# A change to a kernel

A Trainium2 kernel in raw Bass. Each change is traced through the code before it is run; then its result is given, and at the end why.

## The inputs

The reference program's inputs, by name, type and shape:

~~~text
L0_attn_x: float32 [8, 1024, 256]
L0_attn_W_in: float32 [768, 256]
L0_attn_W_out: float32 [256, 256]
L0_ffn_routing_W: float32 [8, 256]
L0_ffn_expert_bias: float32 [8]
L0_ffn_sW1: float32 [256, 128]
L0_ffn_sb1: float32 [128]
L0_ffn_sW2: float32 [128, 256]
L0_ffn_sb2: float32 [256]
L0_ffn_rW1: float32 [8, 256, 128]
L0_ffn_rb1: float32 [8, 128]
L0_ffn_rW2: float32 [8, 128, 256]
L0_ffn_rb2: float32 [8, 256]
L0_c: float32 [8, 256]
L0_wmod: float32 [256, 1536]
~~~

## The kernel

This version passes the check below. Parts that the changes do not touch are left out, as marked.

~~~python
import concourse.bass as bass
from concourse import mybir
from contextlib import ExitStack
import numpy as np
B, S, D = 8, 1024, 256
P = 128
KD = D // P
H, DH = 16, 16
E = 8
NE = E + 1
HID = 4 * D // E
CT = 512
NT = CT // P
CB = S // CT
NC = B * CB
ORDER = 6
ND = ORDER - 1
CLIP = 1.0 - 1e-6
# ... lines 19 to 25 stand in the diff
    tail = np.flip(np.cumsum(np.flip(alpha)))
    beta = np.concatenate([np.zeros(1, np.float32), tail[1:].astype(np.float32), np.zeros(ORDER - 1, np.float32)])
    beta = (beta / beta.sum()).astype(np.float32)
# ... lines 29 to 45 left out
    for (n, half), (g, r) in ROWS.items():
# ... lines 47 to 53 left out
        for half in range(KD):
# ... lines 55 to 65 left out
def build(nc, x_d, w_in_d, w_out_d, rout_d, ebias_d, sw1_d, sb1_d, sw2_d, sb2_d,
# ... lines 67 to 70 left out
    AX = mybir.AxisListType
    EPS_LN, EPS_DEN = 1e-5, 1e-7
    ctx = ExitStack()
    with ctx:
        def sb(name, shape, dt=f32):
            return ctx.enter_context(nc.sbuf_tensor(name, shape, dt))
        def sem(name):
            return ctx.enter_context(nc.semaphore(name))
# ... lines 79 to 84 left out
        ident = cv["ident"]
        before = cv["before"].unsqueeze(1).to_broadcast([P, NT, E * E])
        after = cv["after"].unsqueeze(1).to_broadcast([P, NT, E * E])
        PC = ("-half", "half", "one", "eps", "1/D") + tuple(range(15, 0, -2))
        pool_c = sb("pool_c", [P, len(PC)])
        cfsel = sb("cfsel", [SPL // 2, E, P], bf16)
        winH = sb("winH", [P, KD, 3 * D], f32r)
# ... lines 92 to 98 stand in the diff
        r2 = sb("r2", [SPL, D], f32r)
        mods = sb("mods", [P, 4, KD, B])
        gates = sb("gates", [P, 2, D])
        gate_rows = nc.dram_tensor("gate_rows", [B, 2 * D], f32).ap()
        bqkv = sb("bqkv", [P, 6, B])
# ... lines 104 to 114 stand in the diff
        n2L = sb("n2L", [P, 2, KD, CT], f32r)
        NF = 18
        feat = sb("feat", [P, NF, KD, CT])
        K0, K1, Q0, Q1, V0, KS, KT3, KA, KT5, QSQ, QT3, QA, QT5, W = range(14)
        attn = feat[:, W + 1]
        gated = feat[:, W + 3].rearrange("p h (t d) -> p h t d", t=2)
        carry = sb("carry", [P, ND, KD])
        zero = sb("zero", [P, 1])
        prod = sb("prod", [P, CT])
# ... lines 124 to 133 stand in the diff
        cfR = sb("cfR", [SPL, CT], f32r)
# ... lines 135 to 140 stand in the diff
        def tmp(n):
            v = flat[:, used[0]:used[0] + n]
            used[0] += n
            return v
        win_rows = tmp(6 * D).rearrange("p (m d) -> p m d", m=6)
        winT = tmp(KD * 3 * D).rearrange("p (k e) -> p k e", k=KD)
        wout_rows = tmp(2 * D).rearrange("p (m d) -> p m d", m=2)
# ... lines 148 to 153 stand in the diff
        rt_rows = tmp(D)
        rtF = tmp(KD * E).rearrange("p (k e) -> p k e", k=KD)
        b1_rows = tmp(HID)
        b1T = tmp(NE)
        eb = tmp(1)
        r2f, r2h, r2l = tmp(D), tmp(D), tmp(D)
        gsign, gneg, gabs, gfull = tmp(2 * D), tmp(2 * D), tmp(2 * D), tmp(2 * D)
        assert used[0] <= NF * KD * CT
        tr = [ctx.enter_context(nc.psum_tensor(f"tr{k}", [P, CT], f32)) for k in range(2)]
        ring = [ctx.enter_context(nc.psum_tensor(f"ring{k}", [P, CT], f32)) for k in range(2)]
        cfb = ctx.enter_context(nc.psum_tensor("cfb", [P, CT], f32))
        misc = ctx.enter_context(nc.psum_tensor("misc", [P, CT], f32))
        acc = [ctx.enter_context(nc.psum_tensor(f"acc{k}", [P, 2, D], f32)) for k in range(2)]
        in_win, in_wout, in_small, in_const, in_wmod, in_w1, in_w2, in_r2, in_gates = (
# ... lines 168 to 170 left out
        s_hi, s_mods, s_modps, s_gps, s_g1, s_g2 = (sem(f"setup_{n}") for n in (
# ... lines 172 to 174 left out
        with nc.Block() as block:
            @block.sync
            def _(sp):
# ... lines 178 to 188 left out
                sp.wait_ge(s_g2, 1)
                sp.dma_start(gate_rows, gfull[0:B, :]).then_inc(in_gates, 16)
                sp.wait_ge(in_gates, 16)
# ... lines 192 to 198 left out
                nc.gpsimd.memset(logT[:, :], 0.0).then_inc(s_pow, 1)
                pool.wait_ge(s_pow, len(PC) + 3)
            @block.scalar
# ... lines 202 to 209 stand in the diff
                        act.dma_start(r2f[r + copy * E:r + (copy + 1) * E, :], rb2_d).then_inc(in_r2, 16)
                    act.dma_start(r2f[r + 3 * E:r + 3 * E + 1, :],
# ... lines 212 to 214 left out
                for m in range(6):
                    act.wait_ge(s_tr, 2 + m)
                    for k in range(KD):
                        last = nc.scalar.activation(winT[:, k, m * P:(m + 1) * P], ring[m % 2][:, k * P:(k + 1) * P],
                                                    ACT.Copy, scale=0.25 if m < 4 else 1.0)
                    last.then_inc(s_winT, 1)
                act.wait_ge(s_winT, 6)
                nc.scalar.activation(winH[:, :, :], winT, ACT.Copy).then_inc(s_hi, 1)
                for m in range(2):
                    act.wait_ge(s_tr, 8 + m)
                    for k in range(KD):
                        last = nc.scalar.activation(wo[:, k, m * P:(m + 1) * P], ring[m % 2][:, k * P:(k + 1) * P],
                                                    ACT.Copy)
# ... lines 228 to 233 stand in the diff
                dve.wait_ge(s_tr, 1)
                nc.vector.tensor_copy(scT, tr[0][:, 0:KD * B].rearrange("p (k b) -> p k b", k=KD)).then_inc(s_scT, 1)
                nc.vector.tensor_copy(rtF, tr[0][:, 64:64 + KD * E].rearrange("p (k e) -> p k e", k=KD)).then_inc(s_rtT, 1)
                nc.vector.tensor_copy(b1T, tr[0][:, 128:128 + NE]).then_inc(s_b1T, 1)
# ... lines 238 to 240 left out
                nc.vector.tensor_tensor(rtL[:, :, :], rtF, rtH[:, :, :].bitcast(f32), ALU.subtract).then_inc(s_rtT, 1)
                dve.wait_ge(s_modps, 1)
                mp = misc[:, 0:4 * KD * B].rearrange("p (v k b) -> p v k b", v=4, k=KD)
                for v in range(4):
                    last = nc.vector.tensor_scalar(mods[:, v], mp[:, v], float(v % 2), None, ALU.add)
# ... lines 246 to 268 left out
                nc.vector.tensor_tensor(r2l[0:SPL, :], r2f[0:SPL, :], r2[:, :].bitcast(f32), ALU.subtract).then_inc(s_r2, 1)
                nc.vector.tensor_scalar(r2h[0:SPL, :], r2[:, :].bitcast(f32), cv["rowmask"][0:SPL, 0:1], None,
                                        ALU.mult).then_inc(s_r2, 1)
                dve.wait_ge(s_r2, 3)
# ... lines 273 to 280 stand in the diff
                pe.wait_ge(in_small, 5 * 16)
                pe.wait_ge(s_silu, 1)
                for k in range(KD):
                    nc.tensor.transpose(tr[0][:, k * B:(k + 1) * B], silu_c[0:B, k * P:(k + 1) * P], ident[0:B, 0:B])
                    nc.tensor.transpose(tr[0][:, 64 + k * E:64 + (k + 1) * E], rt_rows[0:E, k * P:(k + 1) * P],
                                        ident[0:E, 0:E])
                nc.tensor.transpose(tr[0][:, 128:128 + NE], b1_rows[0:NE, :], ident[0:NE, 0:NE]).then_inc(s_tr, 1)
                pe.wait_ge(in_win, 16)
                for m in range(6):
                    if m >= 2:
                        pe.wait_ge(s_winT, m - 1)
                    for k in range(KD):
                        last = nc.tensor.transpose(ring[m % 2][:, k * P:(k + 1) * P], win_rows[:, m, k * P:(k + 1) * P],
# ... lines 294 to 296 left out
                for m in range(2):
                    pe.wait_ge(s_winT, 5 + m)
                    for k in range(KD):
                        last = nc.tensor.transpose(ring[m % 2][:, k * P:(k + 1) * P], wout_rows[:, m, k * P:(k + 1) * P],
# ... lines 301 to 304 left out
                for v, col in enumerate((0, 1, 3, 4)):
                    for ch in range(KD):
                        o = (v * KD + ch) * B
                        for k in range(KD):
                            last = nc.tensor.matmul(misc[:, o:o + B], wmod[:, k, col * D + ch * P:col * D + (ch + 1) * P],
# ... lines 310 to 312 left out
                for k in range(KD):
                    last = nc.tensor.matmul(acc[0][0:B], scT[:, k], gcols[:, k], start=(k == 0), stop=(k == KD - 1))
# ... lines 315 to 323 left out
                for e in range(NE):
                    for k in range(KD):
                        nc.tensor.matmul(misc[:, 192 + e * B:192 + (e + 1) * B], w1f[:, e, k], mods[:, 2, k],
                                         start=(k == 0), stop=(k == KD - 1))
                for k in range(KD):
# ... lines 329 to 335 stand in the diff
        rstd_ready = [sem(f"rstd{n}_ready") for n in range(2)]
        norm_ready = [sem(f"normalised{n}") for n in range(2)]
        transposed = [sem(f"transposed{n}") for n in range(2)]
        high_ready = [sem(f"high{n}_ready") for n in range(2)]
        low_ready = [sem(f"low{n}_ready") for n in range(2)]
        ring_filled, ring_copied = sem("ring_filled"), sem("ring_copied")
# ... lines 342 to 357 left out
        gated_ready = sem("gated")
        x1_ready = sem("x1_ready")
        logits_ready, logT_ready, log_tok = sem("logits"), sem("logits_copied"), sem("logits_by_token")
        log_parts = sem("logit_parts")
        exp_ready, inv2_ready = sem("exp_ready"), sem("inverse_of_2_plus_u")
        score_steps, rank_steps = sem("score_steps"), sem("rank_steps")
# ... lines 364 to 372 stand in the diff
        o_v = out_d.rearrange("b (c t p) d -> b c p t d", c=CB, p=P)
        ALL = dict(norm=True, qkv=True, attn=True, second=True, ffn=True)
        def some(*names):
            return {k: k in names for k in ALL}
        FIRST = [(0, 0, some("norm", "qkv", "attn")), (0, 1, some("norm", "qkv", "attn", "second"))]
        LAST = [(B - 1, 0, some("qkv", "attn", "second", "ffn")), (B - 1, 1, some("attn", "second", "ffn")),
# ... lines 379 to 381 left out
        def number(i, p):
            return CB * i + p
        def later(i, p, n):
            return i + (p + n) // CB, (p + n) % CB
        def ring_of(i, p, st):
            names = [u for u in RING if st["ffn" if u[0] == "e" else "qkv"]]
            if st["ffn"]:
# ... lines 389 to 391 left out
                bank = n % 2 if isinstance(i, int) else p % 2
# ... lines 393 to 395 left out
        HALVES = ["k0", "k1", "q0", "q1", "v0", "v1"]
        CHUNK0 = {u: (k, k % 2) for k, u in enumerate(HALVES)}
# ... lines 398 to 407 stand in the diff
            return gates[:, which:which + 1].to_broadcast([P, 2, D])
        def f(n):
            return feat[:, n]
# ... lines 411 to 448 stand in the diff
        def _(pool):
            g = nc.gpsimd
            def k_(what, n):
                at = PC.index(what)
                return pool_c[:, at:at + 1].to_broadcast([P, n])
            def inv_std(n, i, p):
                c = number(i, p)
                pool.wait_ge(stats_ready[n], c + 1)
                ge(pool, norm_ready[n], c)
                m0, m1, s0, s1 = (stats[:, n, :, k] for k in (1, 4, 2, 5))
                t = lambda k: ms[:, n, k]
                g.tensor_tensor(t(0), m0, m1, ALU.add).then_inc(mv_steps[n], 1)
# ... lines 461 to 467 stand in the diff
                g.tensor_tensor(t(6), t(4), t(4), ALU.mult).then_inc(mv_steps[n], 1)
                g.tensor_tensor(t(7), t(5), k_("eps", NT), ALU.add).then_inc(mv_steps[n], 1)
# ... lines 470 to 476 stand in the diff
                g.tensor_tensor(f(W), f(W), f(W + 1), ALU.add).then_inc(added, 1)
                pool.wait_ge(products, ND * c + 4)
# ... lines 479 to 481 left out
            def scores(i, p):
                c = number(i, p)
                n = [0]
                def then(ins):
                    n[0] += 1
                    ins.then_inc(score_steps, 1)
                    pool.wait_ge(score_steps, NSCORE * c + n[0])
# ... lines 489 to 500 left out
                then(g.tensor_tensor(r(AC), r(SP), k_("half", NT * E), ALU.pow))
# ... lines 502 to 512 left out
                def copy(out, in_):
                    ones = k_("one", NT * out.shape[2]).rearrange("p (t e) -> p t e", t=NT)
                    then(g.tensor_tensor(out, in_, ones, ALU.mult))
# ... lines 516 to 530 left out
            def step(i, p, st):
                if st["second"]:
                    inv_std(1, *later(i, p, -1))
                if st["norm"]:
                    inv_std(0, *later(i, p, 2))
                if st["second"]:
                    scores(*later(i, p, -1))
                if st["attn"]:
                    add_orders(i, p)
                if st["second"]:
                    split_weights(*later(i, p, -1))
                if st["ffn"]:
                    add_residual(*later(i, p, -2))
# ... lines 544 to 547 left out
            with pool.Fori(1, B - 1) as i:
                for p in range(CB):
                    step(i, p, ALL)
            for i, p, st in LAST:
                step(i, p, st)
# ... lines 553 to 558 stand in the diff
                    act.wait_ge(transposed[n], 2 * c + k + 1)
                    out = n1H[:, k] if n == 0 else n2H[:, p, k]
                    a.activation(out, tr[k][:, :], ACT.Copy,
                                 scale=col(mods[:, 2 * n + 1, k], i)).then_inc(high_ready[n], 1)
            def copy_qkv(i, p, use, half):
# ... lines 564 to 568 left out
                a.activation(feat[:, (K0 + p, Q0 + p, V0)[m // 2], m % 2], ring[bank][:, :], ACT.Identity,
                             bias=col(bqkv[:, (2, 3, 0, 1, 4, 5)[m]], i)).then_inc(ring_copied, 1)
            def square(i, p, q, which):
# ... lines 572 to 579 left out
                else:
                    act.wait_ge(squares, 6 * c + 3 * q + 1)
                    a.activation(f((qa, qb)[which - 1]), f(s), ACT.Square,
                                 bias=cv["biases"][:, which - 1:which]).then_inc(squares, 1)
            def scale_even(i, p):
                c = number(i, p)
                act.wait_ge(squares, 6 * c + 6)
                act.wait_ge(odd_ready, 4 * c + 3)
                a.activation(f(QSQ), f(QSQ), ACT.Copy, scale=GAMMA[1], bias=-0.5 * GAMMA[1]).then_inc(even_scaled, 1)
                a.activation(f(QA), f(QA), ACT.Copy, scale=GAMMA[3], bias=-0.125 * GAMMA[3]).then_inc(even_scaled, 1)
            def row_biases(i, use):
                act.wait_ge(ring_copied, use["e0"][0])
                a.activation(b1row[:, :], b1[:, i] if isinstance(i, int) else b1[:, bass.ds(i, 1)].rearrange("p a e -> p (a e)"),
                             ACT.Copy).then_inc(b1_row, 1)
            def hidden(i, p, use, e):
                at, bank = use[f"e{e}"]
                act.wait_ge(ring_filled, at + 1)
                if e == 0 and p == 0:
# ... lines 598 to 603 stand in the diff
                ge(act, log_tok, c)
                a.activation(logT[0:E, :], misc[0:E, :], ACT.Identity, bias=col(blog, i)).then_inc(logT_ready, 1)
            def exps(i, p):
# ... lines 607 to 609 left out
                a.activation(route[:, U], route[:, NEG], ACT.Exp).then_inc(exp_ready, 1)
            def combine_rows(i, p):
                c = number(i, p)
                act.wait_ge(split_T, c + 1)
                a.activation(cfB[:, :], misc[0:SPL // 2, :], ACT.Copy).then_inc(cf_ready, 1)
                a.activation(cfR[:, :], misc[0:SPL, :], ACT.Copy).then_inc(cf_ready, 1)
# ... lines 616 to 625 stand in the diff
                if ffn and exp[1] == 0:
# ... lines 627 to 659 stand in the diff
                for which in range(3):
                    square(0, 0, q, which)
            for i, p, st in FIRST:
                step(i, p, st)
# ... lines 664 to 666 left out
            for i, p, st in LAST:
                step(i, p, st)
        @block.vector
        def _(dve):
            v = nc.vector
            def token_stats(n, i, p):
# ... lines 673 to 694 stand in the diff
                    dve.wait_ge(high_ready[n], 2 * c + k + 1)
                    hi = n1H[:, k] if n == 0 else n2H[:, p, k]
                    out = n1L[:, k] if n == 0 else n2L[:, p, k]
                    v.scalar_tensor_tensor(out=out, in0=tr[k][:, :], scalar=col(mods[:, 2 * n + 1, k], i),
                                           in1=hi.bitcast(f32), op0=ALU.mult, op1=ALU.subtract).then_inc(low_ready[n], 1)
            def clip(i, p, use, q):
                dve.wait_ge(ring_copied, use[("k1", "q1")[q]][0] + 1)
                x = (K0, Q0)[q] + p
                v.tensor_scalar(f(x), f(x), CLIP, -CLIP, ALU.min, ALU.max).then_inc(clipped, 1)
            def odd(i, p, q):
                c = number(i, p)
                x, s, t3, t5 = ((K0 + p, KS, KT3, KT5), (Q0 + p, QSQ, QT3, QT5))[q]
                dve.wait_ge(squares, 6 * c + 3 * q + 3)
                if q == 0:
                    ge(dve, summed, 2 * c)
                v.scalar_tensor_tensor(out=f(t3), in0=f(s), scalar=-0.75, in1=f(x),
                                       op0=ALU.add, op1=ALU.mult).then_inc(odd_ready, 1)
                v.scalar_tensor_tensor(out=f(t5), in0=f(t5), scalar=-0.078125, in1=f(x),
                                       op0=ALU.add, op1=ALU.mult).then_inc(odd_ready, 1)
# ... lines 714 to 728 left out
            def prefix(i, p, j):
                c = number(i, p)
                n = ORDERS[j]
                dve.wait_ge(weighted, ND * c + j + 1)
                if p:
                    dve.wait_ge(carried, i + 1)
                for h in range(KD):
                    last = v.tensor_tensor_scan(feat[:, W + n, h], zero[:, 0:1].to_broadcast([P, CT]), feat[:, W + n, h],
                                                carry[:, n, h:h + 1] if p else 0.0, ALU.add, ALU.add)
                last.then_inc(scanned, 1)
# ... lines 739 to 742 left out
            def order_product(i, p, n):
                c = number(i, p)
                w = f(W + n)
                if n == 0:
                    dve.wait_ge(scanned, ND * c + ND)
                    if p == 0:
                        dve.wait_ge(carried, i + 1)
                if n in (1, 3):
                    dve.wait_ge(even_scaled, 2 * c + (n + 1) // 2)
                    v.tensor_tensor(w, w, f(QSQ if n == 1 else QA), ALU.mult).then_inc(products, 1)
                else:
                    if n:
                        dve.wait_ge(odd_ready, 4 * c + 2 + n // 2)
                    v.scalar_tensor_tensor(out=w, in0=w, scalar=GAMMA[n], in1=f((Q0 + p, 0, QT3, 0, QT5)[n]),
                                           op0=ALU.mult, op1=ALU.mult).then_inc(products, 1)
# ... lines 758 to 763 stand in the diff
                                     kcarry[:, :] if p else 0.0, ALU.add, ALU.add).then_inc(ksum_ready, 1)
                dve.wait_ge(summed, 2 * c + 2)
                dve.wait_ge(ksum_ready, c + 1)
                if p == 0:
                    v.tensor_copy(kcarry[:, :], prod[:, CT - 1:CT]).then_inc(kcarried, 1)
                    dve.wait_ge(kcarried, i + 1)
                v.tensor_tensor(prod[:, :], tr[1][:, :], prod[:, :], ALU.mult).then_inc(prod_ready, 1)
# ... lines 771 to 780 left out
            def divide(i, p):
                c = number(i, p)
                dve.wait_ge(numerator, c + 1)
                for k in range(KD):
                    dve.wait_ge(inv_spread, 2 * c + k + 1)
                    v.tensor_tensor(attn[:, k], feat[:, W, k], tr[k][:, :], ALU.mult).then_inc(attn_ready, 1)
            def residual(i, p):
                c = number(i, p)
                dve.wait_ge(gate_loaded[0], 16 * (i + 1))
                for h in range(2):
                    dve.wait_ge(projected, 2 * c + h + 1)
# ... lines 792 to 805 stand in the diff
                v.scalar_tensor_tensor(out=route[:, NEG], in0=route[:, L_], scalar=-1.0, in1=route[:, L_],
                                       op0=ALU.mult, op1=ALU.min).then_inc(log_parts, 1)
                v.tensor_scalar(route[:, MX], route[:, L_], 0.0, None, ALU.max).then_inc(log_parts, 1)
            def inverse2(i, p):
                c = number(i, p)
                dve.wait_ge(exp_ready, c + 1)
                v.tensor_scalar(route[:, DN], route[:, U], 2.0, None, ALU.add).then_inc(inv2_ready, 1)
                dve.wait_ge(inv2_ready, 2 * c + 1)
                v.reciprocal(route[:, RC], route[:, DN]).then_inc(inv2_ready, 1)
            def choose(i, p):
                c = number(i, p)
                at = NRANK * c
                dve.wait_ge(score_steps, NSCORE * c + NSCORE)
# ... lines 819 to 821 left out
                v.tensor_tensor(pair[:, 0], others, own, ALU.is_ge).then_inc(rank_steps, 1)
                v.tensor_tensor(pair[:, 1], others, own, ALU.is_gt).then_inc(rank_steps, 1)
                dve.wait_ge(rank_steps, at + 1)
                g0, g1 = (pair[:, k].rearrange("p t e j -> p t (e j)") for k in range(2))
                v.tensor_tensor(g0, g0, before, ALU.mult).then_inc(rank_steps, 1)
                dve.wait_ge(rank_steps, at + 2)
                v.tensor_tensor(g1, g1, after, ALU.mult).then_inc(rank_steps, 1)
# ... lines 829 to 845 stand in the diff
                dve.wait_ge(gate_loaded[1], 16 * (i + 1))
                ge(dve, stored[1 - p], 16 * (i + p))
                for h in range(2):
                    v.tensor_tensor(fin[:, 2 * h:2 * h + 2], acc[h][:, :, :], gate(1), ALU.mult).then_inc(ffn_gated, 1)
            def step(i, p, st):
                use = ring_of(i, p, st)
                nxt, prev, exp, after2 = later(i, p, 1), later(i, p, -1), later(i, p, -2), later(i, p, 2)
                norm, qkv, attn_, second, ffn = (st[k] for k in ("norm", "qkv", "attn", "second", "ffn"))
# ... lines 854 to 886 stand in the diff
                    den_products(i, p)
# ... lines 888 to 933 stand in the diff
                step(1, p, ALL)
            with dve.Fori(2, B - 1) as i:
                for p in range(CB):
                    step(i, p, ALL)
            for i, p, st in LAST:
                step(i, p, st)
        @block.tensor
        def _(pe):
            mm = nc.tensor.matmul
            def transposes(n, i, p, behind_norm=False):
                c = number(i, p)
                pe.wait_ge(norm_ready[n], c + 1)
                if behind_norm:
                    pe.wait_ge(low_ready[0], 2 * (c + 3))
                else:
# ... lines 949 to 955 stand in the diff
                    + [(wL[k], xH[k]) for k in range(KD)]
                for n, (w, x) in enumerate(terms):
                    last = mm(out, w, x, start=(n == 0), stop=(n == len(terms) - 1))
                return last
            halves = lambda t: [t[:, k] for k in range(KD)]
            def project(i, p, use, half):
# ... lines 962 to 967 left out
                cols = slice(w * P, (w + 1) * P)
# ... lines 969 to 978 left out
            def logits_by_token(i, p):
                c = number(i, p)
                pe.wait_ge(logT_ready, c + 1)
                for t in range(NT):
                    last = nc.tensor.transpose(misc[:, t * P:(t + 1) * P], logT[:, t * P:(t + 1) * P], ident)
# ... lines 984 to 1002 left out
            def denominators(i, p):
# ... lines 1004 to 1006 left out
                for t in range(NT):
                    last = mm(misc[t * QS:(t + 1) * QS, 0:P], cv["densum"],
                              prod[:, t * P:(t + 1) * P], start=True, stop=True)
                last.then_inc(den_ready, 1)
            def spread_inverse(i, p):
                c = number(i, p)
                pe.wait_ge(den_inv, c + 1)
                for k in range(KD):
                    for t in range(NT):
                        last = mm(tr[k][:, t * P:(t + 1) * P], cv["headsel"][:, (t * KD + k) * P:(t * KD + k + 1) * P], denom[:, 1],
                                  start=True, stop=True)
                    last.then_inc(inv_spread, 1)
            def project_out(i, p):
                c = number(i, p)
                pe.wait_ge(attn_ready, 2 * c + 2)
                for t in range(NT):
                    for k in range(KD):
                        last = mm(tr[t // 2][:, (t % 2) * D:(t % 2 + 1) * D], attn[:, k, t * P:(t + 1) * P], wo[:, k],
# ... lines 1025 to 1027 left out
            def combine_by_expert(i, p, behind_attn):
                c = number(i, p)
                pe.wait_ge(split_steps, NSPLIT * c + NSPLIT)
# ... lines 1031 to 1034 left out
                for t in range(NT):
                    last = nc.tensor.transpose(misc[:, t * P:(t + 1) * P], split[:, t], ident)
                last.then_inc(split_T, 1)
            def expert_up(i, p, use, e):
                at, bank = use[f"e{e}"]
                pe.wait_ge(ring_copied, at - 1)
# ... lines 1041 to 1046 stand in the diff
                pe.wait_ge(cf_ready, 2 * c + 2)
                ge(pe, ffn_gated, 2 * c)
                for t in range(NT):
# ... lines 1050 to 1065 stand in the diff
                nxt, prev, exp = later(i, p, 1), later(i, p, -1), later(i, p, -2)
# ... lines 1067 to 1072 stand in the diff
                if ffn:
                    expert_up(*exp, use, 0)
                    expert_up(*exp, use, 1)
                    second_biases(*exp)
                if qkv:
# ... lines 1078 to 1142 left out
~~~

## The check

Each version is built for the chip and then run in the instruction-level simulator with its race detector on. The run must end, and the outputs must be finite and agree with the reference within bounds. A version can fail by a data race, a semaphore race, a deadlock, NaN or inf, wrong values, a read of memory that it has not written, or a refusal by the build. The simulator fills memory that was never written with NaN and refuses most reads of bytes that still belong to an earlier tile.

## Change 1, to the kernel above

~~~diff
--- before.py
+++ after.py
@@ -19,7 +19,6 @@
 HPH = H // KD
 QS = 32
 SPL = 2 * (3 * E + 1)
-XS = 4
 def chebyshev_weights():
     j = np.arange(ORDER, dtype=np.float32)
     alpha = (j + 1.0) ** (-1.5)
@@ -92,7 +91,8 @@
         winL = sb("winL", [P, KD, 3 * D], f32r)
         w1H = sb("w1H", [P, NE, KD, HID], f32r)
         w1L = sb("w1L", [P, NE, KD, HID], f32r)
-        w2 = sb("w2", [P, NE, D])
+        w2H = sb("w2H", [P, NE, D], f32r)
+        w2L = sb("w2L", [P, NE, D], f32r)
         wo = sb("wo", [P, KD, D])
         rtH = sb("rtH", [P, KD, E], f32r)
         rtL = sb("rtL", [P, KD, E], f32r)
@@ -104,11 +104,12 @@
         b1 = sb("b1", [P, B, NE])
         b1row = sb("b1row", [P, NE])
         blog = sb("blog", [E, B])
-        xin = sb("xin", [P, XS, NT, D])
+        xin = sb("xin", [P, NT, D])
+        xres = sb("xres", [P, NT, D])
         x1 = sb("x1", [P, 2, NT, D])
-        ntok = sb("ntok", [P, 2, NT, D])
+        ntok = sb("ntok", [P, NT, D])
         stats = sb("stats", [P, 2, NT, 6])
-        ms = sb("ms", [P, 2, 10, NT])
+        ms = sb("ms", [P, 2, 11, NT])
         n1H = sb("n1H", [P, KD, CT], f32r)
         n1L = sb("n1L", [P, KD, CT], f32r)
         n2H = sb("n2H", [P, 2, KD, CT], f32r)
@@ -124,10 +125,11 @@
         kcarry = sb("kcarry", [P, 1])
         denom = sb("denom", [P, 2, P])
         logT = sb("logT", [P, CT])
-        route = sb("route", [P, 12, NT * E])
-        L_, NEG, U, MX, DN, RC, Z, Z2, PL, SP, AC, CF = range(12)
-        pair = sb("pair", [P, 2, NT, E, E])
-        rank = sb("rank", [P, NT * E])
+        route = sb("route", [P, 10, NT * E])
+        L_, NEG, U, MX, RC, Z, Z2, PL, AC, CF = range(10)
+        DN, SP = Z, RC
+        pair = prod.rearrange("p (g t e j) -> p g t e j", g=2, t=NT, e=E)
+        rank = route[:, L_]
         part = sb("part", [P, 2, NT, E], bf16)
         rest = sb("rest", [P, NT, E])
         split = sb("split", [P, NT, P])
@@ -135,6 +137,8 @@
         cfB = sb("cfB", [SPL // 2, CT], bf16)
         NG = 3
         hid = sb("hid", [P, NG, CT])
+        hidH = sb("hidH", [P, 2, CT], f32r)
+        hidL = sb("hidL", [P, 2, CT], f32r)
         fin = sb("fin", [P, NT, D])
         flat = feat[:, :, :, :].rearrange("p n h t -> p (n h t)")
         used = [0]
@@ -148,6 +152,7 @@
         wmod = tmp(KD * 6 * D).rearrange("p (k n) -> p k n", k=KD)
         w1f = tmp(NE * KD * HID).rearrange("p (e k h) -> p e k h", e=NE, k=KD)
         cfself = tmp(E * P)
+        w2f = tmp(NE * D).rearrange("p (e d) -> p e d", e=NE)
         c_rows = tmp(D)
         silu_c = tmp(D)
         scT = tmp(KD * B).rearrange("p (k b) -> p k b", k=KD)
@@ -202,8 +207,8 @@
             def _(act):
                 act.dma_start(const[:, :], const_d[:, 0:at]).then_inc(in_const, 16)
                 act.dma_start(cfself, const_d[:, at:at + E * P]).then_inc(in_const, 16)
-                act.dma_start(w2[:, 0], sw2_d).then_inc(in_w2, 16)
-                act.dma_start(w2[:, 1:NE], rw2_d.rearrange("e h d -> h e d")).then_inc(in_w2, 16)
+                act.dma_start(w2f[:, 0], sw2_d).then_inc(in_w2, 16)
+                act.dma_start(w2f[:, 1:NE], rw2_d.rearrange("e h d -> h e d")).then_inc(in_w2, 16)
                 for half in range(2):
                     r = half * (SPL // 2)
                     for copy in range(3):
@@ -228,6 +233,8 @@
                     last.then_inc(s_wo, 1)
                 act.wait_ge(in_w1, 32)
                 nc.scalar.activation(w1H[:, :, :, :], w1f, ACT.Copy).then_inc(s_hi, 1)
+                act.wait_ge(in_w2, 32)
+                nc.scalar.activation(w2H[:, :, :], w2f, ACT.Copy).then_inc(s_hi, 1)
                 act.wait_ge(s_wo, 2)
             @block.vector
             def _(dve):
@@ -273,8 +280,9 @@
                 nc.vector.scalar_tensor_tensor(out=r2[:, :], in0=r2l[0:SPL, :], scalar=cv["rowmask"][0:SPL, 1:2],
                                                in1=r2h[0:SPL, :], op0=ALU.mult, op1=ALU.add).then_inc(s_r2, 1)
                 nc.vector.tensor_copy(cfsel[:, :, :], cfself[0:SPL // 2, :].rearrange("p (e m) -> p e m", e=E)).then_inc(s_r2, 1)
+                dve.wait_ge(s_hi, 3)
+                nc.vector.tensor_tensor(w2L[:, :, :], w2f, w2H[:, :, :].bitcast(f32), ALU.subtract)
                 dve.wait_ge(s_r2, 5)
-                dve.wait_ge(in_w2, 32)
             @block.tensor
             def _(pe):
                 pe.wait_ge(in_const, 32)
@@ -329,7 +337,7 @@
                     last = nc.tensor.matmul(misc[0:E, 320:320 + B], rtF[:, k], mods[:, 2, k],
                                             start=(k == 0), stop=(k == KD - 1))
                 last.then_inc(s_bias, 1)
-        x_loaded = [sem(f"x_loaded{p}") for p in range(CB)]
+        x_loaded, res_loaded = sem("x_loaded"), sem("x_residual_loaded")
         stored = [sem(f"stored{p}") for p in range(CB)]
         stats_ready = [sem(f"stats{n}_ready") for n in range(2)]
         mv_steps = [sem(f"mean_var{n}_steps") for n in range(2)]
@@ -364,9 +372,10 @@
         split_steps = sem("split_steps")
         split_T, cf_ready = sem("combine_transposed"), sem("combine_rows")
         cfb_ready, hidw_ready = sem("combine_spread"), sem("hidden_weighted")
+        hidH_ready, hidL_ready = sem("hidden_high"), sem("hidden_low")
         expert_done = sem("expert_done")
         ffn_gated, fin_ready = sem("ffn_gated"), sem("output_ready")
-        NSCORE, NRANK, NSPLIT, NMV = 19, 7, 7, 9
+        NSCORE, NRANK, NSPLIT, NMV = 19, 7, 7, 10
         b1_row = sem("expert_biases_of_row")
         gate_loaded = [sem("ga_loaded"), sem("gb_loaded")]
         x_v = x_d.rearrange("b (c t p) d -> b c p t d", c=CB, p=P)
@@ -398,10 +407,6 @@
         def ge(eng, s, value):
             if not isinstance(value, int) or value > 0:
                 eng.wait_ge(s, value)
-        def xin_of(i, p):
-            if isinstance(i, int):
-                return xin[:, CB * (i % 2) + p]
-            return xin[:, bass.ds(CB * (i % 2) + p, 1)].rearrange("p a t d -> p (a t) d")
         def col(t, i):
             return t[:, i:i + 1] if isinstance(i, int) else t[:, bass.ds(i, 1)]
         def gate(which):
@@ -411,38 +416,42 @@
         block = ctx.enter_context(nc.Block())
         @block.sync
         def _(sp):
-            def load(i, p):
-                ge(sp, x_loaded[p], 16 * i)
-                sp.dma_start(xin_of(i, p), x_v[i, p]).then_inc(x_loaded[p], 16)
+            def load_norm(i, p):
+                ge(sp, norm_ready[0], number(i, p))
+                sp.dma_start(xin[:, :, :], x_v[i, p]).then_inc(x_loaded, 16)
+            def load_residual(i, p):
+                ge(sp, x1_ready, 2 * number(i, p))
+                sp.dma_start(xres[:, :, :], x_v[i, p]).then_inc(res_loaded, 16)
             def store(i, p):
                 sp.wait_ge(fin_ready, 2 * number(i, p) + 2)
                 sp.dma_start(o_v[i, p], fin[:, :, :]).then_inc(stored[p], 16)
             def load_gate(i, which):
                 sp.dma_start(gates[:, which], gate_rows[i, which * D:(which + 1) * D].partition_broadcast(P)) \
                     .then_inc(gate_loaded[which], 16)
-            def step(i, p, stores, loads):
+            def step(i, p, stores):
+                c = number(i, p)
                 if p == 0:
-                    if loads or i < B:
-                        if not isinstance(i, int) or i:
-                            sp.wait_ge(x1_ready, 2 * number(i, 0))
+                    if not isinstance(i, int) or i < B:
+                        ge(sp, x1_ready, 2 * c)
                         load_gate(i, 0)
                     if stores:
                         load_gate(i - 1, 1)
+                if not isinstance(c, int) or c < NC:
+                    load_residual(i, p)
+                if not isinstance(c, int) or c + 3 < NC:
+                    load_norm(*later(i, p, 3))
                 if stores:
                     store(i - 1, p)
-                if loads:
-                    sp.wait_ge(x1_ready, 2 * number(i, p) + 2)
-                    load(i + 2, p)
-            for c in range(XS):
-                load(c // CB, c % CB)
+            for c in range(3):
+                load_norm(*later(0, 0, c))
             for p in range(CB):
-                step(0, p, False, True)
+                step(0, p, False)
             with sp.Fori(1, B - 2) as i:
                 for p in range(CB):
-                    step(i, p, True, True)
+                    step(i, p, True)
             for i in (B - 2, B - 1, B):
                 for p in range(CB):
-                    step(i, p, True, False)
+                    step(i, p, True)
             for p in range(CB):
                 sp.wait_ge(stored[p], 16 * B)
         @block.gpsimd
@@ -461,7 +470,7 @@
                 g.tensor_tensor(t(1), m0, m1, ALU.subtract).then_inc(mv_steps[n], 1)
                 g.tensor_tensor(t(2), s0, s1, ALU.add).then_inc(mv_steps[n], 1)
                 pool.wait_ge(mv_steps[n], NMV * c + 3)
-                g.tensor_tensor(t(3), t(0), k_("half", NT), ALU.mult).then_inc(mv_steps[n], 1)
+                g.tensor_tensor(t(3), t(0), k_("-half", NT), ALU.mult).then_inc(mv_steps[n], 1)
                 g.tensor_tensor(t(4), t(1), k_("half", NT), ALU.mult).then_inc(mv_steps[n], 1)
                 g.tensor_tensor(t(5), t(2), k_("1/D", NT), ALU.mult).then_inc(mv_steps[n], 1)
                 pool.wait_ge(mv_steps[n], NMV * c + 6)
@@ -470,7 +479,9 @@
                 pool.wait_ge(mv_steps[n], NMV * c + 8)
                 g.tensor_tensor(t(8), t(6), t(7), ALU.add).then_inc(mv_steps[n], 1)
                 pool.wait_ge(mv_steps[n], NMV * c + 9)
-                g.tensor_tensor(t(9), t(8), k_("-half", NT), ALU.pow).then_inc(rstd_ready[n], 1)
+                g.tensor_tensor(t(9), t(8), k_("-half", NT), ALU.pow).then_inc(mv_steps[n], 1)
+                pool.wait_ge(mv_steps[n], NMV * c + 10)
+                g.tensor_tensor(t(10), t(3), t(9), ALU.mult).then_inc(rstd_ready[n], 1)
             def add_orders(i, p):
                 c = number(i, p)
                 pool.wait_ge(products, ND * c + 2)
@@ -553,6 +564,13 @@
         @block.scalar
         def _(act):
             a = nc.scalar
+            def normalise(n, i, p):
+                c = number(i, p)
+                act.wait_ge(rstd_ready[n], c + 1)
+                for t in range(NT):
+                    last = a.activation(ntok[:, t], xin[:, t] if n == 0 else x1[:, p, t], ACT.Identity,
+                                        bias=ms[:, n, 10, t:t + 1], scale=ms[:, n, 9, t:t + 1])
+                last.then_inc(norm_ready[n], 1)
             def highs(n, i, p):
                 c = number(i, p)
                 for k in range(KD):
@@ -598,6 +616,12 @@
                     act.wait_ge(b1_row, i + 1)
                 a.activation(hid[:, e % NG], ring[bank][:, :], ACT.Silu,
                              bias=b1row[:, e:e + 1]).then_inc(ring_copied, 1)
+            def hidden_high(i, p, use, e):
+                if e == 0:
+                    act.wait_ge(ring_copied, use["e0"][0] + 1)
+                else:
+                    act.wait_ge(hidw_ready, E * number(i, p) + e)
+                a.activation(hidH[:, e % 2], hid[:, e % NG], ACT.Copy).then_inc(hidH_ready, 1)
             def copy_logits(i, p):
                 c = number(i, p)
                 act.wait_ge(logits_ready, c + 1)
@@ -616,10 +640,13 @@
             def step(i, p, st):
                 use = ring_of(i, p, st)
                 nxt, prev, exp = later(i, p, 1), later(i, p, -1), later(i, p, -2)
-                qkv, attn_, second, ffn = st["qkv"], st["attn"], st["second"], st["ffn"]
+                norm, qkv, attn_, second, ffn = (st[k] for k in ("norm", "qkv", "attn", "second", "ffn"))
                 def silu(e):
                     if ffn:
                         hidden(*exp, use, e)
+                def high(e):
+                    if ffn:
+                        hidden_high(*exp, use, e)
                 def copy(half):
                     if qkv:
                         copy_qkv(*nxt, use, half)
@@ -627,33 +654,52 @@
                     row_biases(exp[0], use)
                 silu(0)
                 silu(1)
+                high(0)
                 if qkv:
                     highs(0, *nxt)
+                if attn_:
+                    scale_even(i, p)
+                if second:
+                    normalise(1, *prev)
                 silu(2)
-                if attn_:
-                    scale_even(i, p)
-                for half in HALVES[:4]:
+                for half in HALVES[:2]:
+                    copy(half)
+                high(1)
+                for half in HALVES[2:4]:
                     copy(half)
                 silu(3)
+                high(2)
                 if second:
                     highs(1, *prev)
                 silu(4)
                 if second:
                     copy_logits(*prev)
+                high(3)
+                if norm:
+                    normalise(0, *later(i, p, 2))
                 if second:
                     exps(*prev)
                 silu(5)
                 copy("v0")
                 copy("v1")
-                for e in range(6, NE):
-                    silu(e)
-                if qkv:
-                    for q in range(2):
-                        for which in range(3):
+                high(4)
+                silu(6)
+                high(5)
+                silu(7)
+                high(6)
+                silu(8)
+                high(7)
+                for q in range(2):
+                    for which in range(3):
+                        if qkv:
                             square(*nxt, q, which)
+                    if q == 0:
+                        high(8)
                 if second:
                     combine_rows(*prev)
+            normalise(0, 0, 0)
             highs(0, 0, 0)
+            normalise(0, 0, 1)
             for half in HALVES:
                 copy_qkv(0, 0, CHUNK0, half)
             for q in range(2):
@@ -673,22 +719,13 @@
                 c = number(i, p)
                 ge(dve, rstd_ready[n], c)
                 if n == 0:
-                    dve.wait_ge(x_loaded[p], 16 * (i + 1))
-                src = xin_of(i, p) if n == 0 else x1[:, p]
+                    dve.wait_ge(x_loaded, 16 * c + 16)
+                src = xin if n == 0 else x1[:, p]
                 for t in range(NT):
                     if n == 1:
                         dve.wait_ge(x1_ready, 2 * c + 1 + t // 2)
                     last = v.bn_stats(stats[:, n, t], src[:, t])
                 last.then_inc(stats_ready[n], 1)
-            def normalise(n, i, p):
-                c = number(i, p)
-                dve.wait_ge(rstd_ready[n], c + 1)
-                ge(dve, transposed[n], 2 * c)
-                src = xin_of(i, p) if n == 0 else x1[:, p]
-                for t in range(NT):
-                    last = v.tensor_scalar(ntok[:, n, t], src[:, t], ms[:, n, 3, t:t + 1], ms[:, n, 9, t:t + 1],
-                                           ALU.subtract, ALU.mult)
-                last.then_inc(norm_ready[n], 1)
             def lows(n, i, p):
                 c = number(i, p)
                 for k in range(KD):
@@ -758,6 +795,7 @@
             def den_products(i, p):
                 c = number(i, p)
                 dve.wait_ge(summed, 2 * c + 1)
+                ge(dve, rank_steps, NRANK * (c - 1))
                 if p:
                     dve.wait_ge(kcarried, i + 1)
                 v.tensor_tensor_scan(prod[:, :], cv["kshift"].to_broadcast([P, CT]), tr[0][:, :],
@@ -792,14 +830,16 @@
                     v.tensor_tensor(gated[:, h], tr[h][:, :].rearrange("p (t d) -> p t d", t=2), gate(0),
                                     ALU.mult).then_inc(gated_ready, 1)
                 ge(dve, fin_ready, 2 * c - 2)
+                dve.wait_ge(res_loaded, 16 * c + 16)
                 for h in range(2):
                     dve.wait_ge(gated_ready, 2 * c + h + 1)
-                    v.tensor_tensor(x1[:, p, 2 * h:2 * h + 2], gated[:, h], xin_of(i, p)[:, 2 * h:2 * h + 2],
+                    v.tensor_tensor(x1[:, p, 2 * h:2 * h + 2], gated[:, h], xres[:, 2 * h:2 * h + 2],
                                     ALU.add).then_inc(x1_ready, 1)
             def logit_parts(i, p):
                 c = number(i, p)
                 dve.wait_ge(log_tok, c + 1)
                 ge(dve, score_steps, NSCORE * c)
+                ge(dve, rank_steps, NRANK * c)
                 v.tensor_copy(route[:, L_].rearrange("p (t e) -> p t e", t=NT),
                               misc.rearrange("p (t e) -> p t e", t=NT)[:, :, 0:E]).then_inc(log_parts, 1)
                 dve.wait_ge(log_parts, 3 * c + 1)
@@ -829,17 +869,22 @@
                 dve.wait_ge(rank_steps, at + 4)
                 v.tensor_tensor(pair[:, 0], pair[:, 0], pair[:, 1], ALU.add).then_inc(rank_steps, 1)
                 dve.wait_ge(rank_steps, at + 5)
-                v.tensor_reduce(rank[:, :], pair[:, 0].rearrange("p t e j -> p (t e) j"), AX.X,
+                v.tensor_reduce(rank, pair[:, 0].rearrange("p t e j -> p (t e) j"), AX.X,
                                 ALU.add).then_inc(rank_steps, 1)
                 dve.wait_ge(rank_steps, at + 6)
                 ge(dve, split_steps, NSPLIT * c)
-                v.scalar_tensor_tensor(out=route[:, CF], in0=rank[:, :], scalar=2.0, in1=route[:, AC],
+                v.scalar_tensor_tensor(out=route[:, CF], in0=rank, scalar=2.0, in1=route[:, AC],
                                        op0=ALU.is_lt, op1=ALU.mult).then_inc(rank_steps, 1)
             def weigh_hidden(i, p, use, e):
                 c = number(i, p)
                 dve.wait_ge(ring_copied, use[f"e{e}"][0] + 1)
                 dve.wait_ge(cfb_ready, E * c + e)
-                v.tensor_tensor(hid[:, e % NG], hid[:, e % NG], cfb[:, :], ALU.mult).then_inc(hidw_ready, 1)
+                h = hid[:, e % NG]
+                v.tensor_tensor(h, h, cfb[:, :], ALU.mult).then_inc(hidw_ready, 1)
+            def hidden_low(i, p, e):
+                dve.wait_ge(hidH_ready, NE * number(i, p) + e + 1)
+                v.tensor_tensor(hidL[:, e % 2], hid[:, e % NG], hidH[:, e % 2].bitcast(f32),
+                                ALU.subtract).then_inc(hidL_ready, 1)
             def output(i, p):
                 c = number(i, p)
                 dve.wait_ge(expert_done, NE * c + NE)
@@ -854,33 +899,38 @@
                 def expert(e):
                     if ffn:
                         weigh_hidden(*exp, use, e)
+                def low(e):
+                    if ffn:
+                        hidden_low(*exp, e)
                 if second:
                     residual(*prev)
                     token_stats(1, *prev)
+                low(0)
                 if qkv:
                     lows(0, *nxt)
+                expert(1)
                 if attn_:
                     weigh(i, p, 0)
-                expert(1)
-                if attn_:
                     weigh(i, p, 1)
+                low(1)
+                if attn_:
                     weigh(i, p, 2)
-                if second:
-                    normalise(1, *prev)
-                if attn_:
                     weigh(i, p, 3)
+                expert(2)
+                if attn_:
                     weigh(i, p, 4)
-                expert(2)
+                if second:
+                    lows(1, *prev)
+                low(2)
                 if norm:
                     token_stats(0, *after2)
-                if second:
-                    lows(1, *prev)
                 if attn_:
                     prefix(i, p, 0)
+                expert(3)
+                if attn_:
                     prefix(i, p, 1)
-                expert(3)
-                if attn_:
                     prefix(i, p, 2)
+                low(3)
                 if second:
                     logit_parts(*prev)
                 if attn_:
@@ -888,46 +938,50 @@
                 if second:
                     inverse2(*prev)
                 expert(4)
-                if attn_:
-                    prefix(i, p, 3)
                 if qkv:
                     clip(*nxt, use, 0)
                     clip(*nxt, use, 1)
                 if attn_:
+                    prefix(i, p, 3)
+                low(4)
+                if attn_:
                     prefix(i, p, 4)
                     carry_over(i, p)
                 expert(5)
                 if attn_:
                     invert(i, p)
                     order_product(i, p, 0)
+                low(5)
+                if attn_:
                     order_product(i, p, 1)
                 expert(6)
                 if attn_:
-                    for n in range(2, ND):
-                        order_product(i, p, n)
+                    order_product(i, p, 2)
+                    order_product(i, p, 3)
+                low(6)
                 expert(7)
+                if attn_:
+                    order_product(i, p, 4)
+                low(7)
+                expert(8)
                 if second:
                     choose(*prev)
-                expert(8)
+                low(8)
                 if attn_:
                     finish_numerator(i, p)
                     divide(i, p)
                 if qkv:
                     odd(*nxt, 0)
                     odd(*nxt, 1)
-                if norm:
-                    normalise(0, *after2)
                 if ffn:
                     output(*exp)
-            for c in range(2):
-                token_stats(0, 0, c)
-                normalise(0, 0, c)
-                if c == 0:
-                    lows(0, 0, 0)
-                    clip(0, 0, CHUNK0, 0)
-                    clip(0, 0, CHUNK0, 1)
-                    odd(0, 0, 0)
-                    odd(0, 0, 1)
+            token_stats(0, 0, 0)
+            lows(0, 0, 0)
+            token_stats(0, 0, 1)
+            for q in range(2):
+                clip(0, 0, CHUNK0, q)
+            for q in range(2):
+                odd(0, 0, q)
             for i, p, st in FIRST:
                 step(i, p, st)
             for p in range(CB):
@@ -949,7 +1003,7 @@
                     ge(pe, gated_ready, 2 * (c - 1 if n == 0 else c + 1))
                 for k in range(KD):
                     for t in range(NT):
-                        last = nc.tensor.transpose(tr[k][:, t * P:(t + 1) * P], ntok[:, n, t, k * P:(k + 1) * P], ident)
+                        last = nc.tensor.transpose(tr[k][:, t * P:(t + 1) * P], ntok[:, t, k * P:(k + 1) * P], ident)
                     last.then_inc(transposed[n], 1)
             def split_product(out, wH, wL, xH, xL):
                 terms = [(wH[k], xH[k]) for k in range(KD)] + [(wH[k], xL[k]) for k in range(KD)] \
@@ -1041,6 +1095,8 @@
                 split_product(ring[bank][:, :], halves(w1H[:, e]), halves(w1L[:, e]),
                               halves(n2H[:, p]), halves(n2L[:, p])).then_inc(ring_filled, 1)
             def spread_weights(i, p, e):
+                if e > 1:
+                    pe.wait_ge(hidw_ready, E * number(i, p) + e - 1)
                 mm(cfb[:, :], cfsel[:, e - 1], cfB[:, :], start=True, stop=True).then_inc(cfb_ready, 1)
             def second_biases(i, p):
                 c = number(i, p)
@@ -1050,16 +1106,12 @@
                     mm(acc[t // 2][:, t % 2], cfR[:, t * P:(t + 1) * P], r2[:, :], start=(t % 2 == 0), stop=False,
                        skip_group_check=True)
             def expert_down(i, p, use, e):
-                c = number(i, p)
-                if e == 0:
-                    pe.wait_ge(ring_copied, use["e0"][0] + 1)
-                else:
-                    pe.wait_ge(hidw_ready, E * c + e)
-                if e < E:
-                    spread_weights(i, p, e + 1)
+                pe.wait_ge(hidL_ready, NE * number(i, p) + e + 1)
                 for t in range(NT):
-                    last = mm(acc[t // 2][:, t % 2], hid[:, e % NG, t * P:(t + 1) * P], w2[:, e], start=False,
-                              stop=(e == E), skip_group_check=True)
+                    cols = slice(t * P, (t + 1) * P)
+                    for x, w in ((hidH, w2H), (hidH, w2L), (hidL, w2H)):
+                        last = mm(acc[t // 2][:, t % 2], x[:, e % 2, cols], w[:, e], start=False,
+                                  stop=(e == E and x is hidL), skip_group_check=True)
                 last.then_inc(expert_done, 1)
             def step(i, p, st):
                 use = ring_of(i, p, st)
@@ -1067,6 +1119,8 @@
                 qkv, attn_, second, ffn = st["qkv"], st["attn"], st["second"], st["ffn"]
                 def expert(e):
                     if ffn:
+                        if e < E:
+                            spread_weights(*exp, e + 1)
                         if e + 2 < NE:
                             expert_up(*exp, use, e + 2)
                         expert_down(*exp, use, e)
~~~

### Trace

1. Hunks in order.
- `XS` goes. `w2` becomes `w2H`/`w2L`. `xin` has one slot and `xres` is new. `ntok` has one slot and `ms` has 11 rows.
- `route` has 10 rows, with `DN, SP = Z, RC`. `pair` is a view of `prod` and `rank` is `route[:, L_]`. `hidH`/`hidL` get two slots each.
- Setup: `w2f` lives in `feat`; ACT makes `w2H`, DVE makes `w2L`.
- Semaphores: `x_loaded` becomes one, `res_loaded`, `hidH_ready` and `hidL_ready` are new, `NMV` is 10.
- SP queue: `load_norm`, `load_residual`. Pool: negated mean and row 10. ACT: `normalise`, `hidden_high`, new step order. DVE: `hidden_low`, waits on `rank_steps`, new step order. PE: `spread_weights` moves ahead of `expert_up`, and `expert_down` does three products.

2. Scratch in `feat`, in floats: 1536+1536+512+3072+2304+1024 = 9984; `w2f` 2304 makes 12288; `c_rows`, `silu_c`, `scT` make 12816; the router and bias rows 13226; three `r2` rows 13994; the four gate rows 16042. The limit is 18·2·512 = 18432, so the assert holds.

3. SBUF. The change is +9216 (`w2L`) −8192 (`xin`/`xres`) −4096 (`ntok`) +16 −256 −2048 −128 +8192 = +2704 bytes. The printed buffers sum to about 206,900 bytes, `feat` being 73,728. The constants visible by use (`ident` 512, `before`/`after` 512, `headsel` about 4096, `densum` about 128, small columns) add about 5.3 KB, giving about 212,200. The Trainium skill's SBUF page gives about 208 KiB usable, 212,992. It fits narrowly; the constant layout itself is left out, so some risk stays.

4. `w2L` carries no increment. Can PE read it early? PE waits `hidL_ready`, which later DVE instructions raise. VectorE is a strict FIFO by the skill's engine pages, and the kernel uses a last increment to cover earlier instructions of a loop. Can ACT overwrite `w2f` in `feat` while DVE still reads it? `copy_qkv` waits `ring_filled`, whose projection takes `n1L` from `lows`, after `w2L` on the same DVE queue. `act.wait_ge(in_w2, 32)` covers the DMA, and `s_hi` at 3 follows winH, w1H, w2H.

5. `xin`. Load c waits `norm_ready[0] >= c`: 0 free, 1 after norm 0, 2 after norm 1. SP step c then loads c+3 after norm c+2, done in ACT step c. DVE's statistics precede `stats_ready`, `rstd_ready` and `norm_ready`, so both readers are finished. `x_loaded >= 16c+16` has one DMA in flight, so no count is met by a neighbour. In the loop i = 1..5 the largest chunk is 11+3 = 14; the tail loads 15 and then stops at `c + 3 < NC`.

6. `xres`. Load c waits `x1_ready >= 2c`, after residual c−1 finished; `res_loaded >= 16c+16` guards residual c in step c+1. SP step c ends on the store of c−2, whose output comes in step c. At i = B no x1 wait precedes `load_gate(B-1, 1)`, but the store of (B−2, 1) before it waited for `fin_ready`.

7. Statistics. Increments: three, three, two, then `t(8)` at 9 and `t(9)` at 10, matching `NMV` 10 and the wait at `NMV * c + 10`. `t(3)` is −mean and `t(10)` is −mean·rstd, so Identity with scale rstd gives the old value. `t(6)` uses `t(4)`, not the negated row.

8. `ntok` lost `ge(dve, transposed[n], 2 * c)`. On ACT the sequence is `highs(0, c+1)`, `normalise(1, c-1)`, `highs(1, c-1)`, `normalise(0, c+2)`. Each `highs` waits `transposed[n]` for both k, so PE has read `ntok` before the next write. Prologue: normalise 0, highs 0, normalise 1; step (0,0) runs highs of chunk 1 and then normalise of chunk 2. The tail keeps the alternation.

9. `hid` has three slots. silu(3) overwrites slot 0: `ring_filled` for e3 comes from `expert_up(3)` in PE `expert(1)`, after `expert_down(0)`, which waited `hidL_ready` 1. ACT's `high(0)` is done too: `low(0)`, which raises `hidL_ready` 1, waited for its `hidH_ready` 1. For e = 8 the same holds with `expert_down(5)`. Chunk changes: `expert_up(0)` follows all nine downs.

10. `hidH[e % 2]`. `high(2)` waits hidw 2, which needed spread(2) at the head of PE `expert(1)`, after `expert_down(0)`; that down waited for `low(0)`. So both readers of slot 0 are done. `high(0)` of the next chunk waits `ring_copied` of e0, behind `expert_down(8)`. `hidL` inherits this through `hidH_ready`. Counts are NE per chunk on each, in order 0 to 8. spread(e) for e > 1 waits `E * c + e - 1`, so `cfb` has been read; spread(1) follows the previous `expert_down(8)`.

11. Aliases. `pair` in `prod`: 2·4·8·8 = 512 = CT. `choose(c-1)` comes after `invert(c)` on DVE; `invert`'s wait is left out, though it consumes PE's denominators. Next, `den_products(c)` waits `NRANK * (c - 1)`: at c = 2 that is 7, one choose done. `rank` over `L_` is closed by `ge(dve, rank_steps, NRANK * c)` in `logit_parts`. `DN` over `Z`: chunk c's write follows `exp_ready`, and `logit_parts` earlier on DVE waited `score_steps` of all earlier chunks. `SP` over `RC` rests on pool lines left out; each pool step there waits for the one before.

12. Deadlock. `low(0)` needs high(0), which needs silu(0). `high(1)` sits between copies k1 and q0; it needs hidw 1, from DVE after `lows(0, nxt)`, whose highs come earlier on ACT. spread(1) precedes `expert_up(2)`, so it precedes k0 in ring order. silu(3) needs `expert_up(3)`, whose spread(2) waits only hidw 1. `high(2)` needs `expert(2)` on DVE after `low(1)`, itself after `high(1)`. `high(4)` follows v0 and v1, before PE `expert(4)`. No cycle appears here. ACT's new order keeps the ring order e0 e1 e2 k0 k1 q0 q1 e3 e4 e5 v0 v1 e6 e7 e8.

13. A remaining question: `lows(1, prev)` now stands before `low(2)`, and `invert` before `low(5)`. If PE placed transposes(1) after `expert(2)`, or the denominators after `expert(5)`, a cycle would form. Those PE lines are left out. ACT's highs(1) between silu(3) and silu(4) fits an earlier place, so nothing printed shows the cycle.

14. Operands. `hidH`/`hidL` and `w2H`/`w2L` are f32r on both sides of the matmul, [128,128] against [128,256]. The three products omit only low·low. `start=False` keeps the bias group opened by `second_biases`.

15. Forecast: pass. The riskiest new access is `hidH[:, e % 2]` overwritten while PE may read it, closed by `act.wait_ge(hidw_ready, E * number(i, p) + e)` through the spread on PE. Residual doubts, in order, are a deadlock in the unseen PE order and the tight SBUF total.

Verdict before the run: it passes the check (chance of passing: 73 in 100).

### Result

The version passed the check.

## Why change 1 passed

A near version deadlocked:

~~~text
DeadlockException: Deadlock detected!
simulate(): machine quiescent with 35 timeline(s) still parked — deadlock:
  core 0 I-1268: parked on SemWait { wait: SyncWait { sync_type: semaphore, id: 133, ant_name: Some("rstd0_ready"), wait_mode: sem_ge_imm, wait_value: Some(2), wait_reg: None }, receive_overhead_ns: 8 }
  core 0 I-2236: parked on SemWait { wait: SyncWait { sync_type: semaphore, id: 144, ant_name: Some("ring_copied"), wait_mode: sem_ge_imm, wait_value: Some(2), wait_reg: None }, receive_overhead_ns: 7 }
[cut]
~~~

From that version to this one:

~~~diff
--- before.py
+++ after.py
@@ -622,5 +622,4 @@
                 else:
                     act.wait_ge(hidw_ready, E * number(i, p) + e)
-                ge(act, expert_done, NE * number(i, p) + e - 1)
                 a.activation(hidH[:, e % 2], hid[:, e % NG], ACT.Copy).then_inc(hidH_ready, 1)
             def copy_logits(i, p):
@@ -977,12 +976,11 @@
                 if ffn:
                     output(*exp)
-            for c in range(2):
-                token_stats(0, 0, c)
-                if c == 0:
-                    lows(0, 0, 0)
-                    clip(0, 0, CHUNK0, 0)
-                    clip(0, 0, CHUNK0, 1)
-                    odd(0, 0, 0)
-                    odd(0, 0, 1)
+            token_stats(0, 0, 0)
+            lows(0, 0, 0)
+            token_stats(0, 0, 1)
+            for q in range(2):
+                clip(0, 0, CHUNK0, q)
+            for q in range(2):
+                odd(0, 0, q)
             for i, p, st in FIRST:
                 step(i, p, st)
~~~

The easiest place to break is the prologue, because the change moves `normalise` from DVE to ACT.

ACT now runs `normalise(0, 0, 0)`, `highs(0, 0, 0)`, `normalise(0, 0, 1)`, and only then `copy_qkv`. The second `normalise` waits for `rstd0_ready` at 2. Pool raises that only after DVE's `token_stats(0, 0, 1)`. DVE's `clip(0, 0, CHUNK0, 0)` waits for `ring_copied` at `CHUNK0["k1"]` 1 + 1 = 2, which `copy_qkv` raises.

So DVE must issue the second statistics before the first clip. The passing version does: `token_stats(0, 0, 1)` stands before `for q in range(2): clip(0, 0, CHUNK0, q)`. Its own waits clear: `x_loaded` 32 needs `norm_ready[0]` 1, from ACT's first `normalise`.

The near version put both clips inside the `c == 0` turn, ahead of the second `token_stats`. The message shows `rstd0_ready` 2 and `ring_copied` 2 parked, the values of ACT's second `normalise` and of DVE's first clip, each behind the other's wait. The other line that differs, the `expert_done` wait in `hidden_high`, comes on ACT only after this prologue, so it is not the wait that parked here. The rule comes from the code: each engine issues its stream in order.

The kernel before the change had the same DVE loop, but there `normalise(0, 0, c)` ran on DVE, so no ACT wait on `rstd0_ready` stood before `copy_qkv`.

On a chip. No chip run of this version is shown, and a pass in the simulator leaves that open.

The trace in hindsight. The forecast was right, but the deadlock search missed the riskiest place. Step 12 traced only the repeated step. Step 8 listed the ACT prologue for `ntok` alone, without setting it against DVE's `clip` and `token_stats`. Steps 9 and 10 close the `hid` and `hidH` reuse soundly.

Step 3 is false at "+16" for `ms`: 2·1·4 floats are 32 bytes, so "+2704 bytes" is +2720.

The pass settles the open doubts of steps 3 and 13 for the build and simulator: the space fits, and the unseen PE order closes no cycle. Step 4's `ring_filled` wait in `copy_qkv`, step 11's `invert` wait and `SP` lines, and step 13 rested on left-out lines.

To carry over. When work moves from one engine's queue to another, set the two prologues side by side as well as the loop bodies: check that no wait newly placed ahead of a producer needs an instruction queued behind that producer's consumer.
